# Quantised cross-attention with residual, followed by a layer-normalised gated feed-forward

A Trainium2 kernel in raw Bass, and a series of changes to it. Each change is traced through the code, then its result is given.

The attention block handles 16 tiles of 128 rows; on every engine `tile_loop` runs `body(0, True)` and then `body(t, False)` for t 1 to 15. Per head, the tensor engine fills four banks of a ring of seven score banks, the vector engine finds the maxima and the bias, the scalar engine writes exponentials into `prob`, and the sync engine transposes them into `probT`. The end of tile t (its last value group, `recip_rows`, `project`, `normalise`, `residual` and the store of `x1`) is issued inside the body of tile t + 1, or after the loop for tile 15. The pool engine repeats the query integers, spreads the softmax reciprocals, adds `bp` to `xres`, rounds the feed-forward weights and stores `x1`. Counting semaphores order all of this, because each engine runs its own stream and buffers such as `xres`, `x1`, `attnT`, `rsum` and `qs_dve` have a single slot.

## The inputs

The reference program's inputs, by name, type and shape:

~~~text
x: float32 [8, 256, 512]
ctx_2048: float32 [8, 256, 512]
L0_xattn_Wq: float32 [512, 512]
L0_xattn_bq: float32 [512]
L0_xattn_Wkv: float32 [512, 1024]
L0_xattn_bkv: float32 [1024]
L0_xattn_Wp: float32 [512, 512]
L0_xattn_bp: float32 [512]
L0_ffn_w_gating: float32 [2, 512, 2048]
L0_ffn_w_linear: float32 [2048, 512]
~~~

## The kernel

This version passes the check below. Parts that the changes do not touch are left out, as marked.

~~~python
import concourse.bass as bass
from concourse import mybir
from contextlib import ExitStack
import math
FP32 = mybir.dt.float32
BF16 = mybir.dt.bfloat16
FP16 = mybir.dt.float16
FP8 = mybir.dt.float8e4
U8 = mybir.dt.uint8
ALU = mybir.AluOpType
ACT = mybir.ActivationFunctionType
AX_X = mybir.AxisListType.X
P = 128
T = 2048
D = 512
H = 16
HD = D // H
NT = T // P
DC = D // P
F = 2048
BANK = 512
PARTS = 3
GROUP = 4
NG = H // GROUP
RING = 7
UNITS = T // BANK
PBUF = 4
ROUND = 12582912.0
LN255 = math.log(255.0)
SCALE = float(1.0 / math.sqrt(HD))
EPS = 1e-5
E4M3_SHIFT = float(2 ** 20)
E4M3_LEAST = 24576.0
def wait(eng, sem, value):
    if isinstance(value, int) and value <= 0:
        return
    eng.wait_ge(sem, value)
def carry(eng, passed):
    eng.sem_inc(passed, 1)
def projections(nc, x2, c2, A_Wq, A_bq, A_Wkv, A_bkv, keep):
    k3T, vint, vsum, vscale, qint, stats, ident = keep
    ctx = ExitStack()
    with ctx:
        sb = lambda name, shape, dt: ctx.enter_context(nc.sbuf_tensor(name, shape, dt))
        pb = lambda name: ctx.enter_context(nc.psum_tensor(name, [P, BANK], FP32))
        sem = lambda name: ctx.enter_context(nc.semaphore(name))
# ... lines 47 to 78 left out
        ps_q = [pb(f"ps_q{i}") for i in range(2)]
        s_wkv, s_wq, s_bias = sem("wkv_in"), sem("wq_in"), sem("biases_in")
        s_ctx = [sem(f"ctx_in{i}") for i in range(2)]
        s_x = [sem(f"x_in{i}") for i in range(2)]
# ... lines 83 to 98 left out
        s_vdiv, s_vint, s_vpair, s_vsum = sem("v_divided"), sem("v_rounded"), sem("v_pair_sums"), sem("v_block_sums")
        s_stat, s_qkept, s_passed = sem("q_stats"), sem("q_scale_kept"), sem("passed")
        def tiles(body, last=None):
            def run(eng, first, more):
                for p in range(2):
                    body(0, p, p)
# ... lines 105 to 108 left out
        with nc.Block() as block:
            @block.sync
            def _(sp):
                for p in range(2):
                    sp.dma_start(ctx_in[:, p, :], c2[p * P:(p + 1) * P, :]).then_inc(s_ctx[p], 16)
                    sp.dma_start(x_in[:, p, :], x2[p * P:(p + 1) * P, :]).then_inc(s_x[p], 16)
                    if p == 0:
                        sp.dma_start(Wq[:, :, :], A_Wq.rearrange("(c p) n -> p c n", p=P)).then_inc(s_wq, 16)
                def kT(i, n, p):
                    sp.wait_ge(s_klo, n + 1)
                    carry(sp, s_passed)
                    sp.dma_start(k3T[:, :, bass.ds(n * P, P)],
                                 krep[:, p, :, :, :].rearrange("t h a d -> t (h a d)"),
                                 transpose=True).then_inc(s_kT[p], 16)
                with sp.Fori(0, NT // 2 - 1) as i:
                    for p in range(2):
                        n = i * 2 + p
                        sp.wait_ge(s_ctxT_ps, n + 1)
                        carry(sp, s_passed)
                        sp.dma_start(ctx_in[:, p, :], c2[bass.ds((n + 2) * P, P), :]).then_inc(s_ctx[p], 16)
                        sp.wait_ge(s_xT_ps, n + 1)
                        carry(sp, s_passed)
                        sp.dma_start(x_in[:, p, :], x2[bass.ds((n + 2) * P, P), :]).then_inc(s_x[p], 16)
                        kT(i, n, p)
                for p in range(2):
# ... lines 134 to 145 left out
            def _(act):
                act.dma_start(Wkv[:, :, :], A_Wkv.rearrange("(c p) n -> p c n", p=P)).then_inc(s_wkv, 16)
                act.dma_start(bk[:, :], A_bkv[0:D].partition_broadcast(P)).then_inc(s_bias, 16)
                act.dma_start(bv[:, :], A_bkv[D:2 * D].partition_broadcast(P)).then_inc(s_bias, 16)
                act.dma_start(bq[:, :], A_bq.partition_broadcast(P)).then_inc(s_bias, 16)
                def body(i, n, p):
                    act.wait_ge(s_var, n + 1)
                    wait(act, s_rstd, n)
                    nc.scalar.activation(std[:, :], mv[:, 1:2], ACT.Sqrt).then_inc(s_std, 1)
                    act.wait_ge(s_ctxT_ps, n + 1)
                    wait(act, s_v_ps, n - 1)
                    nc.scalar.copy(ctxT[:, p, :, :], ps_ctxT[:, :].rearrange("p (c t) -> p c t", c=DC)).then_inc(s_ctxT, 1)
                    act.wait_ge(s_xT_ps, n + 1)
                    wait(act, s_q_ps, n - 1)
                    nc.scalar.copy(xT[:, p, :, :], ps_xT[:, :].rearrange("p (c t) -> p c t", c=DC)).then_inc(s_xT, 1)
                    act.wait_ge(s_kval, n + 1)
                    wait(act, s_kT[p], 16 * i)
                    if isinstance(n, int) and n < 2:
                        act.wait_ge(s_krep0, 1)
                    nc.scalar.copy(krep[:, p, :, 0, :], kf[:, :, :]).then_inc(s_khi, 1)
                    act.wait_ge(s_krest, n + 1)
                    nc.scalar.copy(krep[:, p, :, 1, :], kf[:, :, :]).then_inc(s_kmid, 1)
# ... lines 168 to 182 left out
                def body(i, n, p):
                    pe.wait_ge(s_ctx[p], 16 * (i + 1))
                    wait(pe, s_ctxT, n)
                    for c in range(DC):
                        last = nc.tensor.transpose(ps_ctxT[:, c * P:(c + 1) * P], ctx_in[:, p, c * P:(c + 1) * P], ident[:, :])
                    last.then_inc(s_ctxT_ps, 1)
                    pe.wait_ge(s_xn, n + 1)
                    wait(pe, s_xT, n)
                    for c in range(DC):
                        last = nc.tensor.transpose(ps_xT[:, c * P:(c + 1) * P], x_in[:, p, c * P:(c + 1) * P], ident[:, :])
                    last.then_inc(s_xT_ps, 1)
                    if isinstance(n, int) and n == 0:
                        pe.wait_ge(s_wq, 16)
                        pe.wait_ge(s_wkv, 16)
                    else:
                        q_product(n - 1, 1 - p)
                    pe.wait_ge(s_ctxT, n + 1)
                    wait(pe, s_kf, n - 1)
                    for c in range(DC):
                        last = nc.tensor.matmul(ps_k[p][:, :], ctxT[:, p, c, :], Wkv[:, c, 0:D],
                                                start=(c == 0), stop=(c == DC - 1))
                    last.then_inc(s_k_ps, 1)
                    wait(pe, s_vf, n - 1)
                    for c in range(DC):
                        last = nc.tensor.matmul(ps_v[p][:, :], ctxT[:, p, c, :], Wkv[:, c, D:2 * D],
                                                start=(c == 0), stop=(c == DC - 1))
                    last.then_inc(s_v_ps, 1)
# ... lines 210 to 225 left out
            def _(dve):
                dve.wait_ge(s_bias, 48)
                nc.vector.tensor_scalar(bq[:, :], bq[:, :], SCALE, None, ALU.mult).then_inc(s_bq, 1)
                dve.wait_ge(s_bq, 1)
                def q_quantise(n, p):
# ... lines 231 to 240 left out
                    nc.vector.reciprocal(qrecip[:, :], qscale[:, :]).then_inc(s_qrecip, 1)
                    nc.vector.tensor_copy(stats[:, bass.ds(n, 1), 0, :].rearrange("p a h -> p (a h)"), qscale[:, :]).then_inc(s_qkept, 1)
                    dve.wait_ge(s_qrecip, n + 1)
                    nc.vector.tensor_tensor(qf[:, :, :], qf[:, :, :], qrecip[:, :].unsqueeze(2).broadcast_to([P, H, HD]),
                                            ALU.mult).then_inc(s_qdiv, 1)
                    dve.wait_ge(s_qdiv, n + 1)
                    nc.vector.tensor_scalar(qint[:, bass.ds(n * D, D)], qflat, ROUND, -ROUND,
                                            ALU.add, ALU.add).then_inc(s_qint, 1)
                    dve.wait_ge(s_qint, n + 1)
                    dve.wait_ge(s_qkept, n + 1)
                def body(i, n, p):
                    dve.wait_ge(s_x[p], 16 * (i + 1))
                    nc.vector.bn_stats(bn[:, :], x_in[:, p, :]).then_inc(s_bn, 1)
                    dve.wait_ge(s_bn, n + 1)
                    carry(dve, s_passed)
                    nc.vector.bn_aggr(mv[:, :], bn[:, :]).then_inc(s_mv, 1)
                    dve.wait_ge(s_mv, n + 1)
                    nc.vector.tensor_scalar(mv[:, 1:2], mv[:, 1:2], EPS, None, ALU.add).then_inc(s_var, 1)
                    dve.wait_ge(s_std, n + 1)
                    nc.vector.reciprocal(rstd[:, :], std[:, :]).then_inc(s_rstd, 1)
                    dve.wait_ge(s_rstd, n + 1)
                    nc.vector.tensor_scalar(x_in[:, p, :], x_in[:, p, :], mv[:, 0:1], rstd[:, :],
                                            ALU.subtract, ALU.mult).then_inc(s_xn, 1)
                    dve.wait_ge(s_xn, n + 1)
                    if not (isinstance(n, int) and n == 0):
                        q_quantise(n - 1, 1 - p)
                    kflat = kf[:, :, :].rearrange("p h d -> p (h d)")
                    dve.wait_ge(s_k_ps, n + 1)
                    wait(dve, s_klo, n)
                    nc.vector.tensor_tensor(kflat, ps_k[p][:, :], bk[:, :], ALU.add).then_inc(s_kf, 1)
                    dve.wait_ge(s_kf, n + 1)
                    nc.vector.tensor_reduce(kmax[:, :], kf[:, :, :], axis=AX_X, op=ALU.max,
                                            apply_absolute_value=True).then_inc(s_kmax, 1)
                    dve.wait_ge(s_kmax, n + 1)
                    nc.vector.tensor_scalar(kscale[:, :], kmax[:, :], 1.0 / 127.0, 1e-8, ALU.mult, ALU.max).then_inc(s_kscale, 1)
                    dve.wait_ge(s_kscale, n + 1)
                    nc.vector.reciprocal(krecip[:, :], kscale[:, :]).then_inc(s_krecip, 1)
                    dve.wait_ge(s_krecip, n + 1)
                    nc.vector.tensor_tensor(kf[:, :, :], kf[:, :, :], krecip[:, :].unsqueeze(2).broadcast_to([P, H, HD]),
                                            ALU.mult).then_inc(s_kdiv, 1)
                    dve.wait_ge(s_kdiv, n + 1)
                    nc.vector.tensor_scalar(kflat, kflat, ROUND, -ROUND, ALU.add, ALU.add).then_inc(s_kround, 1)
                    dve.wait_ge(s_kround, n + 1)
                    nc.vector.tensor_tensor(kf[:, :, :], kf[:, :, :], kscale[:, :].unsqueeze(2).broadcast_to([P, H, HD]),
                                            ALU.mult).then_inc(s_kval, 1)
                    dve.wait_ge(s_v_ps, n + 1)
                    nc.vector.tensor_tensor(Vf[:, bass.ds(n, 1), :].rearrange("p a d -> p (a d)"), ps_v[p][:, :],
                                            bv[:, :], ALU.add).then_inc(s_vf, 1)
                    dve.wait_ge(s_khi, n + 1)
                    nc.vector.tensor_tensor(kf[:, :, :], kf[:, :, :], krep[:, p, :, 0, :], ALU.subtract).then_inc(s_krest, 1)
                    dve.wait_ge(s_kmid, n + 1)
                    nc.vector.tensor_tensor(krep[:, p, :, 2, :], kf[:, :, :], krep[:, p, :, 1, :], ALU.subtract).then_inc(s_klo, 1)
# ... lines 293 to 329 left out
def attention(nc, x2, A_Wp, A_bp, A_wg, A_wl, x1_d, wg_d, wl_d, keep, x1_mv):
    k3T, vint, vsum, vscale, qint, stats, ident = keep
    WG = 2 * D * F // P // NT
    WL = F * D // P // NT
    WC = WG + WL
# ... lines 335 to 339 left out
    with ctx:
        sb = lambda name, shape, dt: ctx.enter_context(nc.sbuf_tensor(name, shape, dt))
        sem = lambda name: ctx.enter_context(nc.semaphore(name))
# ... lines 343 to 347 left out
        bp = sb("bp", [P, D], FP32)
        xres = sb("xres", [P, D], FP32)
        x1 = sb("x1", [P, D], FP32)
        attn = sb("attn", [P, DC, P], FP32)
        attnT = sb("attnT", [P, DC, P], FP32)
        rsum = sb("rsum", [P, H, HD], FP32)
        minus = sb("minus", [P, P], FP16)
        qs_act = sb("qs_act", [P, H], FP32)
        qs_dve = sb("qs_dve", [P, 2, H], FP32)
        max4 = sb("max4", [P, 2, UNITS], FP32)
        junk4 = sb("junk4", [P, 2, UNITS], FP32)
        bias = sb("bias", [P, 4], FP32)
        parts = sb("parts", [P, H, UNITS], FP32)
        total = sb("total", [P, H], FP32)
        rtotal = sb("rtotal", [P, H], FP32)
        bn = sb("bn2", [P, 6], FP32)
        mv = sb("mv2", [P, 2], FP32)
        w_neg = sb("w_neg", [P, WC], FP32)
        w_in = sb("w_in", [P, WC], FP32)
        w_sig = sb("w_sig", [P, WC], FP32)
        w_out = sb("w_out", [P, WC], BF16)
        ps = ctx.enter_context(nc.psum_tensor("scores", [P, RING * BANK], FP32))
        pm = ctx.enter_context(nc.psum_tensor("misc", [P, BANK], FP32))
        low = prob[:, :, :].rearrange("p b k -> p (b k)").bitcast(U8).rearrange("p (b k two) -> p b k two", b=PBUF, two=2)
        s_scores = sem("scores_ready")
        s_umax, s_bias = sem("unit_max"), sem("bias_ready")
        s_exp = sem("exp_written")
        s_pT = [sem(f"prob_transposed{i}") for i in range(PBUF)]
        s_qrep, s_q3T, s_qrep0 = sem("q_repeated"), sem("q_transposed"), sem("qrep_cleared")
        s_qsa, s_qsd = sem("q_scales_act"), sem("q_scales_dve")
        s_pv, s_attn = sem("pv_in_psum"), sem("attn_copied")
        s_total, s_rtotal, s_rsum = sem("softmax_sums"), sem("softmax_recips"), sem("recips_spread")
        s_R, s_attnT = sem("recip_rows_in_psum"), sem("attn_normalised")
        s_proj, s_x1 = sem("projection_in_psum"), sem("x1_ready")
        s_xres, s_xb, s_x1out = sem("x_in_again"), sem("x_biased"), sem("x1_stored")
        s_bn, s_mv, s_kept = sem("bn2_done"), sem("mean_var2"), sem("moments_kept")
        s_wabs = sem("w_abs")
        s_win, s_wsig, s_wsum, s_wr, s_wout = (sem("w_loaded"), sem("w_sigma"), sem("w_summed"),
                                               sem("w_rounded"), sem("w_stored"))
        s_Wp, s_bp, s_const, s_go, s_passed = sem("Wp_in"), sem("bp_in"), sem("constants"), sem("prob_filled"), sem("passed_b")
        def tile_loop(eng, body):
            body(0, True)
            with eng.Fori(1, NT) as t:
                body(t, False)
        def bank_free(unit):
            if unit >= RING:
                return 0, (unit - RING) // 2 + 1
            before = max(v for v in range(H * UNITS) if v % RING == unit % RING)
            return 1, before // 2 + 1
        with nc.Block() as block:
            @block.sync
            def _(sp):
                sp.dma_start(Wp[:, :, :], A_Wp.rearrange("(c p) n -> p c n", p=P)).then_inc(s_Wp, 16)
                sp.dma_start(bp[:, :], A_bp.partition_broadcast(P)).then_inc(s_bp, 16)
                def q_transpose(count, g):
                    wait(sp, s_q3T, 16 * count)
                    carry(sp, s_passed)
                    sp.dma_start(q3T[:, g * GROUP:(g + 1) * GROUP, :],
                                 qrep[:, g * GROUP:(g + 1) * GROUP, :, :].rearrange("t h a d -> t (h a d)"),
                                 transpose=True).then_inc(s_q3T, 16)
                sp.wait_ge(s_qrep, 1)
                for g in range(NG):
                    q_transpose(g, g)
                def body(t, first):
                    for h in range(H):
                        g, j = h // GROUP, h % GROUP
                        if h == 12:
                            if not first:
                                sp.wait_ge(s_x1, t)
                                carry(sp, s_passed)
                            sp.dma_start(xres[:, :], x2[bass.ds(t * P, P), :]).then_inc(s_xres, 16)
                        sp.wait_ge(s_exp, t * (2 * H) + 2 * (h + 1))
                        carry(sp, s_passed)
                        wait(sp, s_pv, t * NG + g - 1)
                        carry(sp, s_passed)
                        sp.dma_start(probT[:, g % 2, :, j, :], prob[:, h % PBUF, :], transpose=True).then_inc(s_pT[h % PBUF], 16)
                        if j == GROUP - 1:
                            sp.wait_ge(s_scores, t * (H * UNITS) + (h + 1) * UNITS)
                            carry(sp, s_passed)
                            if g == 0:
                                sp.wait_ge(s_qrep, t + 2)
                                carry(sp, s_passed)
                            q_transpose(t * NG + NG + g, g)
                tile_loop(sp, body)
                sp.wait_ge(s_q3T, 16 * NG * (NT + 1))
            @block.gpsimd
            def _(pool):
                nc.gpsimd.memset(qrep[:, :, 3, :], 0.0).then_inc(s_qrep0, 1)
                nc.gpsimd.memset(minus[:, :], -1024.0).then_inc(s_const, 1)
                pool.wait_ge(s_qrep0, 1)
                def q_repeat(t):
                    src = qint[:, bass.ds(t * D, D)].rearrange("p (h d) -> p h d", h=H)
                    nc.gpsimd.tensor_copy(qrep[:, :, 0:3, :], src.unsqueeze(2).broadcast_to([P, H, PARTS, HD])).then_inc(s_qrep, 1)
                q_repeat(0)
                pool.wait_ge(s_bp, 16)
                def spread(t):
                    pool.wait_ge(s_rtotal, t * NG + NG)
                    carry(pool, s_passed)
                    nc.gpsimd.tensor_copy(rsum[:, :, :], rtotal[:, :].unsqueeze(2).broadcast_to([P, H, HD])).then_inc(s_rsum, 1)
                    pool.wait_ge(s_xres, 16 * (t + 1))
                    nc.gpsimd.tensor_tensor(xres[:, :], xres[:, :], bp[:, :], ALU.add).then_inc(s_xb, 1)
                def store(t):
                    pool.wait_ge(s_x1, t + 1)
                    pool.dma_start(x1_d[bass.ds(t * P, P), :], x1[:, :]).then_inc(s_x1out, 16)
                    pool.wait_ge(s_x1out, (t + 1) * 16)
                def body(t, first):
                    wait(pool, s_wsum, t)
                    pool.dma_start(w_in[:, 0:WG], wg_flat[bass.ds(t, 1), :, :].rearrange("a p c -> p (a c)")).then_inc(s_win, 16)
                    pool.dma_start(w_in[:, WG:WC], wl_flat[bass.ds(t, 1), :, :].rearrange("a p c -> p (a c)")).then_inc(s_win, 16)
                    pool.wait_ge(s_q3T, t * 64 + 64)
                    carry(pool, s_passed)
                    q_repeat(t + 1)
                    if not first:
                        spread(t - 1)
                    pool.wait_ge(s_win, t * 32 + 32)
                    carry(pool, s_passed)
                    nc.gpsimd.tensor_scalar(w_sig[:, :], w_in[:, :], E4M3_SHIFT, 0.0, ALU.mult, ALU.max).then_inc(s_wabs, 1)
                    nc.gpsimd.tensor_scalar(w_neg[:, :], w_in[:, :], -E4M3_SHIFT, 0.0, ALU.mult, ALU.max).then_inc(s_wabs, 1)
                    pool.wait_ge(s_wabs, t * 3 + 2)
                    nc.gpsimd.tensor_tensor(w_sig[:, :], w_sig[:, :], w_neg[:, :], ALU.add).then_inc(s_wabs, 1)
                    pool.wait_ge(s_wabs, t * 3 + 3)
                    carry(pool, s_passed)
                    nc.gpsimd.tensor_scalar(w_sig[:, :], w_sig[:, :], E4M3_LEAST, None, ALU.max).then_inc(s_wsig, 1)
                    pool.wait_ge(s_wsig, t + 1)
                    nc.gpsimd.tensor_tensor(w_in[:, :], w_in[:, :], w_sig[:, :], ALU.add).then_inc(s_wsum, 1)
                    pool.wait_ge(s_wsum, t + 1)
                    wait(pool, s_wout, t * 32)
                    nc.gpsimd.tensor_tensor(w_out[:, :], w_in[:, :], w_sig[:, :], ALU.subtract).then_inc(s_wr, 1)
                    pool.wait_ge(s_wr, t + 1)
                    pool.dma_start(wgd_flat[bass.ds(t, 1), :, :].rearrange("a p c -> p (a c)"), w_out[:, 0:WG]).then_inc(s_wout, 16)
                    pool.dma_start(wld_flat[bass.ds(t, 1), :, :].rearrange("a p c -> p (a c)"), w_out[:, WG:WC]).then_inc(s_wout, 16)
                    if not first:
                        store(t - 1)
                tile_loop(pool, body)
                spread(NT - 1)
                store(NT - 1)
                pool.wait_ge(s_x1out, 16 * NT)
                pool.wait_ge(s_wout, 32 * NT)
            @block.tensor
            def _(pe):
                def pv_part(t, g, c):
                    if c == 0:
                        for j in range(GROUP):
                            pe.wait_ge(s_pT[j], t * 64 + (g + 1) * 16)
                    nc.tensor.matmul(pm[:, 0:P], vsum[:, c, g * P:(g + 1) * P], minus[:, :], start=(c == 0), stop=False,
                                     skip_group_check=True)
                    for kb in range(4 * c, 4 * c + 4):
                        for j in range(GROUP):
                            last = nc.tensor.matmul(pm[j * HD:(j + 1) * HD, 0:P],
                                                    vint[:, kb, g * P + j * HD:g * P + (j + 1) * HD],
                                                    probT[:, g % 2, kb, j, :], start=False,
                                                    stop=(kb == NT - 1), skip_group_check=True)
                    if c == 3:
                        last.then_inc(s_pv, 1)
                def recip_rows(t):
                    pe.wait_ge(s_rsum, t + 1)
                    pe.wait_ge(s_attn, t * NG + NG)
                    for g in range(NG):
                        last = nc.tensor.matmul(pm[:, g * P:(g + 1) * P],
                                                rsum[:, g * GROUP:(g + 1) * GROUP, :].rearrange("p h d -> p (h d)"),
                                                ident[:, :], start=True, stop=True)
                    last.then_inc(s_R, 1)
                def project(t, c):
                    if c == 0:
                        pe.wait_ge(s_attnT, t + 1)
                    last = nc.tensor.matmul(pm[:, :], attnT[:, c, :], Wp[:, c, :], start=(c == 0), stop=(c == DC - 1),
                                            skip_group_check=True)
                    if c == DC - 1:
                        last.then_inc(s_proj, 1)
                def jobs(h, t, first):
                    if not first:
                        if h in (2, 3):
                            if h == 2:
                                pe.wait_ge(s_attn, t * NG - 1)
                            pv_part(t - 1, 3, 2 * h - 4)
                            pv_part(t - 1, 3, 2 * h - 3)
                        if h == 4:
                            recip_rows(t - 1)
                        if h in (5, 6, 7, 8):
                            project(t - 1, h - 5)
                    for g, at in ((0, 9), (1, 11), (2, 14)):
                        if h in (at, at + 1):
                            if h == at:
                                if g == 0:
                                    wait(pe, s_x1, t)
                                else:
                                    pe.wait_ge(s_attn, t * NG + g)
                            pv_part(t, g, 2 * (h - at))
                            pv_part(t, g, 2 * (h - at) + 1)
                def body(t, first):
                    for h in range(H):
                        if h % GROUP == 0:
                            pe.wait_ge(s_q3T, t * 64 + (h // GROUP + 1) * 16)
                        for u in range(UNITS):
                            unit = h * UNITS + u
                            back, halves_done = bank_free(unit)
                            if not (first and back):
                                pe.wait_ge(s_exp, (t - back) * (2 * H) + halves_done)
                            b = unit % RING
                            nc.tensor.matmul(ps[:, b * BANK:(b + 1) * BANK], q3T[0:PARTS * HD, h, :],
                                             k3T[0:PARTS * HD, h, u * BANK:(u + 1) * BANK],
                                             start=True, stop=True).then_inc(s_scores, 1)
                        jobs(h, t, first)
                pe.wait_ge(s_const, 1)
                pe.wait_ge(s_Wp, 16)
                tile_loop(pe, body)
                last = NT - 1
                pe.wait_ge(s_attn, last * NG + 3)
                for c in range(4):
                    pv_part(last, 3, c)
                recip_rows(last)
                for c in range(DC):
                    project(last, c)
            @block.vector
            def _(dve):
                nc.vector.memset(parts[:, :, :], 0.0).then_inc(s_go, 1)
                nc.vector.memset(prob[:, :, :], 1024.0).then_inc(s_go, 1)
                def totals(t, g):
                    hs = slice(g * GROUP, (g + 1) * GROUP)
                    dve.wait_ge(s_exp, t * (2 * H) + 2 * GROUP * (g + 1))
                    if g == 0:
                        wait(dve, s_rsum, t)
                    nc.vector.tensor_reduce(total[:, hs], parts[:, hs, :], axis=AX_X, op=ALU.add).then_inc(s_total, 1)
                    dve.wait_ge(s_total, t * NG + g + 1)
                    nc.vector.reciprocal(rtotal[:, hs], total[:, hs]).then_inc(s_rtotal, 1)
                def normalise(t):
                    dve.wait_ge(s_R, t + 1)
                    nc.vector.tensor_tensor(attnT[:, :, :], attn[:, :, :], pm[:, :].rearrange("p (c t) -> p c t", c=DC),
                                            ALU.mult).then_inc(s_attnT, 1)
                def residual(t):
                    dve.wait_ge(s_proj, t + 1)
                    dve.wait_ge(s_xb, t + 1)
                    nc.vector.tensor_tensor(x1[:, :], pm[:, :], xres[:, :], ALU.add).then_inc(s_x1, 1)
                    dve.wait_ge(s_x1, t + 1)
                    nc.vector.bn_stats(bn[:, :], x1[:, :]).then_inc(s_bn, 1)
                def moments(t):
                    dve.wait_ge(s_bn, t + 1)
                    carry(dve, s_passed)
                    nc.vector.bn_aggr(mv[:, :], bn[:, :]).then_inc(s_mv, 1)
                    dve.wait_ge(s_mv, t + 1)
                    nc.vector.tensor_copy(x1_mv[:, bass.ds(t, 1), :].rearrange("p a m -> p (a m)"), mv[:, :]).then_inc(s_kept, 1)
                def body(t, first):
                    wait(dve, s_bias, t * H)
                    nc.vector.tensor_copy(qs_dve[:, :, :], stats[:, bass.ds(t, 1), 1:3, :].rearrange("p a s h -> p (a s) h")).then_inc(s_qsd, 1)
                    for h in range(H):
                        for u in range(UNITS):
                            unit = h * UNITS + u
                            b = unit % RING
                            dve.wait_ge(s_scores, t * (H * UNITS) + unit + 1)
                            nc.vector.tensor_reduce(max4[:, h % 2, u:u + 1], ps[:, b * BANK:(b + 1) * BANK],
                                                    axis=AX_X, op=ALU.max).then_inc(s_umax, 1)
                        if h == 0:
                            dve.wait_ge(s_qsd, t + 1)
                        dve.wait_ge(s_umax, t * (H * UNITS) + (h + 1) * UNITS)
                        back = t * (2 * H) + 2 * (h - 3)
                        wait(dve, s_exp, back)
                        carry(dve, s_passed)
                        nc.vector.tensor_tensor_reduce(out=junk4[:, h % 2, :], in0=max4[:, h % 2, :],
                                                       in1=qs_dve[:, 1, h:h + 1].broadcast_to([P, UNITS]),
                                                       scale=qs_dve[:, 0, h:h + 1], scalar=3.0e38, op0=ALU.add, op1=ALU.min,
                                                       accum_out=bias[:, h % 4:h % 4 + 1]).then_inc(s_bias, 1)
                        if not first:
                            if h == 2:
                                totals(t - 1, 3)
                            if h == 5:
                                normalise(t - 1)
                            if h == 9:
                                residual(t - 1)
                            if h == 10:
                                moments(t - 1)
                        if h in (6, 10, 14):
                            totals(t, (h - 6) // 4)
                tile_loop(dve, body)
                last = NT - 1
                totals(last, 3)
                normalise(last)
                residual(last)
                moments(last)
                dve.wait_ge(s_kept, NT)
            @block.scalar
            def _(act):
                act.wait_ge(s_go, 2)
                def scaled(t, g):
                    act.wait_ge(s_pv, t * NG + g + 1)
                    if g == 0:
                        wait(act, s_attnT, t)
                    nc.scalar.activation(attn[:, g, :], pm[:, 0:P], ACT.Copy, scale=vscale[:, g:g + 1]).then_inc(s_attn, 1)
                def body(t, first):
                    wait(act, s_exp, t * (2 * H))
                    nc.scalar.copy(qs_act[:, :], stats[:, bass.ds(t, 1), 0, :].rearrange("p a h -> p (a h)")).then_inc(s_qsa, 1)
                    act.wait_ge(s_qsa, t + 1)
                    for h in range(H):
                        act.wait_ge(s_bias, t * H + h + 1)
                        wait(act, s_pT[h % PBUF], t * 64 + (h // PBUF) * 16)
                        if h % GROUP == 0:
                            wait(act, s_total, (t - 1) * NG + h // GROUP + 1)
                        for half in range(2):
                            unit = h * UNITS + 2 * half
                            b = unit % RING
                            steps = ((0, b, 2),) if b + 1 < RING else ((0, b, 1), (1, 0, 1))
                            for k, bank, banks in steps:
                                at = (2 * half + k) * BANK
                                last = nc.scalar.activation(low[:, h % PBUF, at:at + banks * BANK, 0],
                                                            ps[:, bank * BANK:(bank + banks) * BANK], ACT.Exp,
                                                            bias=bias[:, h % 4:h % 4 + 1], scale=qs_act[:, h:h + 1],
                                                            accum_out=parts[:, h, 2 * half + k:2 * half + k + 1])
                            last.then_inc(s_exp, 1)
                        if not first and h == 3:
                            scaled(t - 1, 3)
                        if h in (10, 12, 15):
                            scaled(t, {10: 0, 12: 1, 15: 2}[h])
                tile_loop(act, body)
                scaled(NT - 1, 3)
def ffn(nc, x1_d, wg_d, wl_d, out2, x1_mv):
    TC = BANK
    NC = T // TC
    TT = TC // P
    HT = F // P
    PIECES = HT // 2
    LAG = 3
    ctx = ExitStack()
    with ctx:
        sb = lambda name, shape, dt: ctx.enter_context(nc.sbuf_tensor(name, shape, dt))
        pb = lambda name: ctx.enter_context(nc.psum_tensor(name, [P, BANK], FP32))
        sem = lambda name: ctx.enter_context(nc.semaphore(name))
# ... lines 673 to 693 left out
        s_yT = [sem(f"y_transposed{i}") for i in range(2)]
        s_x1 = [sem(f"x1_in{i}") for i in range(NC)]
        s_var, s_std, s_rstd, s_y8, s_y16 = (sem("variance_eps2"), sem("std2_done"), sem("rstd2_done"),
                                             sem("y_rounded"), sem("y_bf16"))
# ... lines 698 to 702 left out
        with nc.Block() as block:
            def store(sp, c):
                sp.wait_ge(s_of, TT * (c + 1))
                sp.dma_start(out2[c * TC:(c + 1) * TC, :].rearrange("(a p) d -> p a d", p=P), of[:, :, :]).then_inc(s_store, 16)
            @block.sync
            def _(sp):
                for c in range(NC):
                    sp.dma_start(x1[:, c * TT:(c + 1) * TT, :],
                                 x1_d[c * TC:(c + 1) * TC, :].rearrange("(a p) d -> p a d", p=P)).then_inc(s_x1[c], 16)
                for t in range(NT):
                    sp.wait_ge(s_y16, t + 1)
# ... lines 714 to 719 left out
            def _(act):
# ... lines 721 to 728 left out
                nc.scalar.activation(std[:, :], x1_mv[:, :, 1], ACT.Sqrt).then_inc(s_std, 1)
                def body(c, first):
                    for h in range(HT):
                        n = c * HT + h
                        b = h % 2
                        act.wait_ge(s_g, n + 1)
                        wait(act, s_gelu, n - 1)
                        nc.scalar.copy(gate[:, b, :], ps_g[b][:, :]).then_inc(s_gate, 1)
                        act.wait_ge(s_gate, n + 1)
                        wait(act, s_prod, n - 1)
                        nc.scalar.activation(gelu[:, b, :], gate[:, b, :], ACT.Gelu_apprx_tanh).then_inc(s_gelu, 1)
                    for a in range(TT):
                        act.wait_ge(s_o, c * TT + a + 1)
                        wait(act, s_of, (c - 1) * TT + a + 1)
                        nc.scalar.copy(ob[:, a, :], ps_o[a][:, :]).then_inc(s_ob, 1)
# ... lines 744 to 747 left out
            def _(dve):
# ... lines 749 to 752 left out
                for t in range(NT):
                    if t % TT == 0:
                        dve.wait_ge(s_x1[t // TT], 16)
                    wait(dve, s_y16, t - 1)
                    nc.vector.tensor_scalar(y8[:, t % 2, :], x1[:, t, :], x1_mv[:, t, 0:1], rstd[:, t:t + 1],
# ... lines 758 to 760 left out
                    nc.vector.tensor_copy(y16[:, t % 2, :], y8[:, t % 2, :]).then_inc(s_y16, 1)
                def body(c, first, par=None):
                    for h in range(HT):
                        n = c * HT + h
                        b = h % 2
                        dve.wait_ge(s_u, n + 1)
                        nc.vector.tensor_copy(up[:, b, :], ps_u[b][:, :]).then_inc(s_up, 1)
                        dve.wait_ge(s_up, n + 1)
                        dve.wait_ge(s_gelu, n + 1)
                        nc.vector.tensor_tensor(act_b[:, b, :], gelu[:, b, :], up[:, b, :], ALU.mult).then_inc(s_prod, 1)
                        dve.wait_ge(s_prod, n + 1)
                        wait(dve, s_hid, n - 1)
                        nc.vector.tensor_scalar(sig[:, b, :], act_b[:, b, :], -E4M3_SHIFT, E4M3_LEAST,
                                                ALU.mult, ALU.max).then_inc(s_sig, 1)
                        dve.wait_ge(s_sig, 2 * n + 1)
                        nc.vector.scalar_tensor_tensor(out=sig[:, b, :], in0=act_b[:, b, :], scalar=E4M3_SHIFT,
                                                       in1=sig[:, b, :], op0=ALU.mult, op1=ALU.max).then_inc(s_sig, 1)
                        dve.wait_ge(s_sig, 2 * n + 2)
                        nc.vector.tensor_tensor(summed[:, b, :], act_b[:, b, :], sig[:, b, :], ALU.add).then_inc(s_sum, 1)
                    for a in range(TT):
                        dve.wait_ge(s_ob, c * TT + a + 1)
                        if a == 0:
                            wait(dve, s_store, c * 16)
                        nc.vector.tensor_tensor(of[:, a, :], ob[:, a, :], x1[:, c * TT + a, :], ALU.add).then_inc(s_of, 1)
# ... lines 785 to 787 left out
            def _(pool):
                def body(c, first):
                    for h in range(HT):
                        n = c * HT + h
                        pool.wait_ge(s_sum, n + 1)
                        wait(pool, s_lin, n - 3)
                        nc.gpsimd.tensor_tensor(hid[:, h % 4, :], summed[:, h % 2, :], sig[:, h % 2, :], ALU.subtract).then_inc(s_hid, 1)
# ... lines 795 to 798 left out
            def _(pe):
                def linear(c, h):
# ... lines 801 to 810 left out
                    else:
                        pe.wait_ge(s_o, (c + 1) * TT)
                        pe.sem_inc(s_lin, 1)
                def body(c, first):
                    for h in range(HT):
                        n = c * HT + h
                        b = h % 2
                        if h % 2 == 0 and c == 0:
                            pe.wait_ge(s_w[h // 2], 48)
                        if h == 0:
                            for i in range(2):
                                pe.wait_ge(s_yT[i], 16 * TT // 2 * (c + 1))
                        wait(pe, s_gate, n - 1)
                        for k in range(DC):
                            last = nc.tensor.matmul(ps_g[b][:, :], wg[:, 0, k, h * P:(h + 1) * P],
                                                    yT[:, k, c * TC:(c + 1) * TC], start=(k == 0), stop=(k == DC - 1))
                        last.then_inc(s_g, 1)
                        wait(pe, s_up, n - 1)
                        for k in range(DC):
                            last = nc.tensor.matmul(ps_u[b][:, :], wg[:, 1, k, h * P:(h + 1) * P],
                                                    yT[:, k, c * TC:(c + 1) * TC], start=(k == 0), stop=(k == DC - 1))
                        last.then_inc(s_u, 1)
                        if h >= LAG:
                            linear(c, h - LAG)
                    for h in range(HT - LAG, HT):
                        linear(c, h)
                for c in range(NC):
                    body(c, c == 0)
def build(nc, A_x, A_ctx, A_Wq, A_bq, A_Wkv, A_bkv, A_Wp, A_bp, A_wg, A_wl, out):
    x2 = A_x.rearrange("b s d -> (b s) d")
    c2 = A_ctx.rearrange("b s d -> (b s) d")
    out2 = out.rearrange("b s d -> (b s) d")
    x1_d = nc.dram_tensor("x1_scratch", (T, D), FP32, kind="Internal").ap()
    wg_d = nc.dram_tensor("wg_scratch", (2, D, F), BF16, kind="Internal").ap()
    wl_d = nc.dram_tensor("wl_scratch", (F, D), BF16, kind="Internal").ap()
    with nc.sbuf_tensor("x1_mv", [P, NT, 2], FP32) as x1_mv:
      ctx = ExitStack()
      with ctx:
        sb = lambda name, shape, dt: ctx.enter_context(nc.sbuf_tensor(name, shape, dt))
# ... lines 850 to 858 left out
        s_pad = ctx.enter_context(nc.semaphore("pad_cleared"))
        with nc.Block() as block:
            @block.vector
            def _(dve):
                nc.vector.memset(keep[4][:, NT * D:], 0.0).then_inc(s_pad, 1)
                dve.wait_ge(s_pad, 1)
        projections(nc, x2, c2, A_Wq, A_bq, A_Wkv, A_bkv, keep)
        attention(nc, x2, A_Wp, A_bp, A_wg, A_wl, x1_d, wg_d, wl_d, keep, x1_mv)
      ffn(nc, x1_d, wg_d, wl_d, out2, x1_mv)
_INS = ['x', 'ctx_2048', 'L0_xattn_Wq', 'L0_xattn_bq', 'L0_xattn_Wkv', 'L0_xattn_bkv', 'L0_xattn_Wp', 'L0_xattn_bp',
        'L0_ffn_w_gating', 'L0_ffn_w_linear']
def kernel(**inputs):
# ... lines 871 to 876 left out
    for name in _INS:
        a = _np.ascontiguousarray(inputs[name])
        arrays[f"in_{name}_dram"] = a
        args.append(nc.dram_tensor(f"in_{name}_dram", a.shape, _mybir.dt.from_np(a.dtype), kind="ExternalInput").ap())
    args.append(nc.dram_tensor("out_0_dram", (8, 256, 512), _mybir.dt.float32, kind="ExternalOutput").ap())
# ... lines 882 to 885 left out
~~~

## The check

Each version is built for the chip and then run in the instruction-level simulator with its race detector on. The run must end, and the outputs must be finite and agree with the reference within bounds. A version can fail by a data race (a PSUM bank conflict among them), a semaphore race, a deadlock, NaN or inf, wrong values, a read of memory that it has not written, or a refusal by the build. The simulator fills memory that was never written with NaN and refuses most reads of bytes that still belong to an earlier tile.

## Change 1, to the kernel above

~~~diff
--- before.py
+++ after.py
@@ -409,26 +409,24 @@
                 for g in range(NG):
                     q_transpose(g, g)
                 def body(t, first):
+                    if not first:
+                        wait(sp, s_x1, t - 1)
+                        carry(sp, s_passed)
+                        sp.dma_start(xres[:, :], x2[bass.ds((t - 1) * P, P), :]).then_inc(s_xres, 16)
                     for h in range(H):
                         g, j = h // GROUP, h % GROUP
-                        if h == 12:
-                            if not first:
-                                sp.wait_ge(s_x1, t)
-                                carry(sp, s_passed)
-                            sp.dma_start(xres[:, :], x2[bass.ds(t * P, P), :]).then_inc(s_xres, 16)
                         sp.wait_ge(s_exp, t * (2 * H) + 2 * (h + 1))
-                        carry(sp, s_passed)
                         wait(sp, s_pv, t * NG + g - 1)
                         carry(sp, s_passed)
                         sp.dma_start(probT[:, g % 2, :, j, :], prob[:, h % PBUF, :], transpose=True).then_inc(s_pT[h % PBUF], 16)
                         if j == GROUP - 1:
                             sp.wait_ge(s_scores, t * (H * UNITS) + (h + 1) * UNITS)
-                            carry(sp, s_passed)
                             if g == 0:
                                 sp.wait_ge(s_qrep, t + 2)
-                                carry(sp, s_passed)
                             q_transpose(t * NG + NG + g, g)
                 tile_loop(sp, body)
+                sp.wait_ge(s_x1, NT - 1)
+                sp.dma_start(xres[:, :], x2[(NT - 1) * P:NT * P, :]).then_inc(s_xres, 16)
                 sp.wait_ge(s_q3T, 16 * NG * (NT + 1))
             @block.gpsimd
             def _(pool):
~~~

The load of `xres` moves from `h == 12` to the head of the next tile's `body`, with a last load after `tile_loop`, and three `carry` calls go. Two things are to be checked: whether each load of `xres` follows the `residual` that read the previous tile and precedes the `spread` that counts it in `s_xres`, and whether each transpose stays ordered behind `s_exp`, `s_scores` and `s_qrep`.

The branch `if not first:` runs for t 1 to 15 and loads tiles 0 to 14; the line after `tile_loop` loads tile 15. That is sixteen loads and 256 counts. The load of tile t - 1 waits for `s_x1` at t - 1, which from t 2 on `residual(t - 2)` raises with the instruction that reads `xres`. That residual waited for `s_xb` at t - 1, so the in-place add was over as well. `spread(t - 1)` asks for 16t, exactly t loads. No circle closes: the sync engine arrives here after `s_exp` for head 15 of tile t - 1, and the vector engine issues that head's bias after `residual(t - 2)` at h 9.

`carry` only executes `eng.sem_inc(passed, 1)`. The Trainium skill's page on DMA bandwidth and descriptors says that the issuing sequencer performs semaphore waits before dispatch. `s_exp` stands ahead of the `probT` transpose, and `s_scores`, with `s_qrep` at g 0, ahead of the `q3T` transpose. All of them hold when the transpose is issued.

Verdict: it passes the check.

Result: the version passed the check.

## Change 2, on top of change 1

~~~diff
--- before.py
+++ after.py
@@ -416,13 +416,16 @@
                     for h in range(H):
                         g, j = h // GROUP, h % GROUP
                         sp.wait_ge(s_exp, t * (2 * H) + 2 * (h + 1))
+                        carry(sp, s_passed)
                         wait(sp, s_pv, t * NG + g - 1)
                         carry(sp, s_passed)
                         sp.dma_start(probT[:, g % 2, :, j, :], prob[:, h % PBUF, :], transpose=True).then_inc(s_pT[h % PBUF], 16)
                         if j == GROUP - 1:
                             sp.wait_ge(s_scores, t * (H * UNITS) + (h + 1) * UNITS)
+                            carry(sp, s_passed)
                             if g == 0:
                                 sp.wait_ge(s_qrep, t + 2)
+                                carry(sp, s_passed)
                             q_transpose(t * NG + NG + g, g)
                 tile_loop(sp, body)
                 sp.wait_ge(s_x1, NT - 1)
@@ -447,7 +450,6 @@
                 def store(t):
                     pool.wait_ge(s_x1, t + 1)
                     pool.dma_start(x1_d[bass.ds(t * P, P), :], x1[:, :]).then_inc(s_x1out, 16)
-                    pool.wait_ge(s_x1out, (t + 1) * 16)
                 def body(t, first):
                     wait(pool, s_wsum, t)
                     pool.dma_start(w_in[:, 0:WG], wg_flat[bass.ds(t, 1), :, :].rearrange("a p c -> p (a c)")).then_inc(s_win, 16)
@@ -570,11 +572,13 @@
                     nc.vector.reciprocal(rtotal[:, hs], total[:, hs]).then_inc(s_rtotal, 1)
                 def normalise(t):
                     dve.wait_ge(s_R, t + 1)
+                    wait(dve, s_proj, t)
                     nc.vector.tensor_tensor(attnT[:, :, :], attn[:, :, :], pm[:, :].rearrange("p (c t) -> p c t", c=DC),
                                             ALU.mult).then_inc(s_attnT, 1)
                 def residual(t):
                     dve.wait_ge(s_proj, t + 1)
                     dve.wait_ge(s_xb, t + 1)
+                    wait(dve, s_x1out, t * 16)
                     nc.vector.tensor_tensor(x1[:, :], pm[:, :], xres[:, :], ALU.add).then_inc(s_x1, 1)
                     dve.wait_ge(s_x1, t + 1)
                     nc.vector.bn_stats(bn[:, :], x1[:, :]).then_inc(s_bn, 1)
~~~

The three `carry` calls return, `store` no longer waits for its own DMA, and `normalise` and `residual` gain waits on `s_proj` and `s_x1out`. Two things are to be checked: whether the `s_x1out` wait in `residual` keeps `x1` unchanged until the previous tile's store has read it, and whether every count that the two new waits ask for is reached without waiting on the vector engine itself.

Each store adds 16 to `s_x1out`, and `residual(t)` now asks for 16t before it writes `x1`. `store(t)` waits for `s_x1` at t + 1, which `residual(t)` raises only after its own wait for 16t. One store is therefore in flight at a time, and 16t means that stores 0 to t - 1 have landed in full. The write of `x1` follows the read by `store(t - 1)`.

`store(t - 1)` is the last line of the pool's body(t). The pool's direct waits on the vector engine in that body are `s_rtotal` at 4t, from `totals(t - 1, 3)` at h 2 of body(t), and `s_x1` at t, from `residual(t - 1)` at h 9. Both precede `residual(t)`, which stands at h 9 of body(t + 1) or after the loop. `normalise(t)` asks for `s_proj` at t; `residual(t - 1)` waited for that same count earlier in the vector stream. Neither wait depends on a vector instruction behind it. The restored `carry` calls only increment `s_passed`.

Verdict: it passes the check.

Result: the version passed the check.

## Change 3, on top of change 2

~~~diff
--- before.py
+++ after.py
@@ -450,6 +450,7 @@
                 def store(t):
                     pool.wait_ge(s_x1, t + 1)
                     pool.dma_start(x1_d[bass.ds(t * P, P), :], x1[:, :]).then_inc(s_x1out, 16)
+                    pool.wait_ge(s_x1out, (t + 1) * 16)
                 def body(t, first):
                     wait(pool, s_wsum, t)
                     pool.dma_start(w_in[:, 0:WG], wg_flat[bass.ds(t, 1), :, :].rearrange("a p c -> p (a c)")).then_inc(s_win, 16)
@@ -572,13 +573,11 @@
                     nc.vector.reciprocal(rtotal[:, hs], total[:, hs]).then_inc(s_rtotal, 1)
                 def normalise(t):
                     dve.wait_ge(s_R, t + 1)
-                    wait(dve, s_proj, t)
                     nc.vector.tensor_tensor(attnT[:, :, :], attn[:, :, :], pm[:, :].rearrange("p (c t) -> p c t", c=DC),
                                             ALU.mult).then_inc(s_attnT, 1)
                 def residual(t):
                     dve.wait_ge(s_proj, t + 1)
                     dve.wait_ge(s_xb, t + 1)
-                    wait(dve, s_x1out, t * 16)
                     nc.vector.tensor_tensor(x1[:, :], pm[:, :], xres[:, :], ALU.add).then_inc(s_x1, 1)
                     dve.wait_ge(s_x1, t + 1)
                     nc.vector.bn_stats(bn[:, :], x1[:, :]).then_inc(s_bn, 1)
~~~

The wait on `s_x1out` returns to `store`, and the waits on `s_proj` in `normalise` and on `s_x1out` in `residual` are removed. Two things are to be checked: whether `s_xb` at `t + 1` implies that the store of tile `t - 1` has finished reading `x1`, and whether `s_R` at `t + 1` implies that `project` of tile `t - 1` has finished reading `attnT`.

In the pool's body(t) the last call is `store(t - 1)`, which again ends with a wait for `s_x1out` at 16t. The pool waits after every store, so one store is in flight and 16t counts t whole stores. The add in `spread(t)`, which raises `s_xb` to t + 1, comes later in the same stream, in body(t + 1) or after the loop for t 15. `dve.wait_ge(s_xb, t + 1)` in `residual(t)` therefore passes only once `store(t - 1)` has finished with `x1`.

`project(t - 1, c)` reads `attnT` at h 5 to 8 of the tensor engine's body(t), and its last matmul raises `s_proj` to t. `residual(t - 1)` waits for that count at h 9 of the vector body(t). `totals(t, 3)` follows it in the vector stream and supplies `s_rtotal` at 4t + 4. `spread(t)` needs that count before it raises `s_rsum` to t + 1, and `recip_rows(t)` needs `s_rsum` before it raises `s_R` to t + 1. So `s_R` at t + 1 stands behind the last read of `attnT`, and `normalise(t)` may overwrite it.

Verdict: it passes the check.

Result: the version passed the check.

## Change 4, on top of change 2

~~~diff
--- before.py
+++ after.py
@@ -443,6 +443,7 @@
                 pool.wait_ge(s_bp, 16)
                 def spread(t):
                     pool.wait_ge(s_rtotal, t * NG + NG)
+                    wait(pool, s_R, t)
                     carry(pool, s_passed)
                     nc.gpsimd.tensor_copy(rsum[:, :, :], rtotal[:, :].unsqueeze(2).broadcast_to([P, H, HD])).then_inc(s_rsum, 1)
                     pool.wait_ge(s_xres, 16 * (t + 1))
~~~

In `spread`, a wait on `s_R` for the previous tile is added between the wait on `s_rtotal` and the `carry`. Two things are to be checked: whether `recip_rows(t - 1)` can always raise `s_R` to `t` without needing anything the pool engine issues after this wait, and whether the copy into `rsum` remains ordered behind both the reciprocals in `rtotal` and the last read of `rsum`.

`recip_rows(t - 1)` runs at h 4 of the tensor engine's body(t). It needs `s_rsum` at t, raised by the copy in `spread(t - 1)`, and `s_attn` at 4t, raised by `scaled(t - 1, 3)` on the scalar engine. The queries of tile t were transposed behind `s_qrep` at t + 1, from `q_repeat(t)` in the pool's body(t - 1). All of this pool work precedes `spread(t)`. Moreover, `s_rtotal` at 4t + 4 needs `totals(t, 3)`, and the vector engine issues that after `normalise(t - 1)`, which waits for `s_R` at t. The new count is already there when the pool arrives, and at t 0 it is zero.

The copy reads `rtotal` and overwrites `rsum`. The wait for 4t + 4 still stands first and covers all four reciprocals of tile t. The last readers of `rsum` are the four matmuls of `recip_rows(t - 1)`, whose last one raises `s_R` to t. Both waits and the `carry` precede `nc.gpsimd.tensor_copy(rsum[:, :, :], ...)` in the pool stream, so the copy stays behind its source and its previous reader.

Verdict: it passes the check.

Result: the version passed the check.

## Change 5, on top of change 2

~~~diff
--- before.py
+++ after.py
@@ -443,6 +443,7 @@
                 pool.wait_ge(s_bp, 16)
                 def spread(t):
                     pool.wait_ge(s_rtotal, t * NG + NG)
+                    wait(pool, s_R, t)
                     carry(pool, s_passed)
                     nc.gpsimd.tensor_copy(rsum[:, :, :], rtotal[:, :].unsqueeze(2).broadcast_to([P, H, HD])).then_inc(s_rsum, 1)
                     pool.wait_ge(s_xres, 16 * (t + 1))
@@ -578,7 +579,6 @@
                 def residual(t):
                     dve.wait_ge(s_proj, t + 1)
                     dve.wait_ge(s_xb, t + 1)
-                    wait(dve, s_x1out, t * 16)
                     nc.vector.tensor_tensor(x1[:, :], pm[:, :], xres[:, :], ALU.add).then_inc(s_x1, 1)
                     dve.wait_ge(s_x1, t + 1)
                     nc.vector.bn_stats(bn[:, :], x1[:, :]).then_inc(s_bn, 1)
~~~

A wait on `s_R` is added in `spread`, and the wait on `s_x1out` in `residual` is removed. Two things are to be checked: whether the remaining waits keep `residual` from overwriting `x1` until the previous tile's store DMA has finished reading it, and whether `s_R` can reach `t` before `spread(t)` without depending on later pool work.

`store(t - 1)` closes the pool's body(t): it waits for `s_x1` at t, issues the DMA that reads `x1`, and returns. In this block `s_x1out` is now waited for only by `pool.wait_ge(s_x1out, 16 * NT)` after the loop. The pool goes on to body(t + 1), where `spread(t)` raises `s_xb` to t + 1. `residual(t)` waits for `s_proj` and `s_xb` at t + 1 and then overwrites `x1`. `s_xb` shows only that the store was issued. The Trainium skill's DMA page gives the full completion count as the sign that a transfer is over, and `residual(t)` requires none of it. At t 1 the vector engine may write `x1` while `store(0)` still reads it for `x1_d`.

`s_R` at t does arrive: `s_rtotal` at 4t + 4 follows `normalise(t - 1)`, which waited for it, and `recip_rows(t - 1)` needs from this engine only work issued before `spread(t)`. That count comes from the tensor engine, which does not wait for the store, so it adds no order for `x1`. The write and the DMA's read race.

Verdict: it fails with a data race.

Result: the version failed with a data race.

~~~text
RaceCondition: Single-core race (core 0)
WRITE(x1) without proper synchronization with prior op READ(x1) that updates x1_stored to 16, but this WRITE only waited on x1_stored >= 0. The prior op is SDMA packets on SWDGE queue 0 (qPoolDynamic) engines 0,1,2,3,4,5,6,7,8,9,10,11,12,13,14,15 (#8 on engine 0).
Prior Instruction I-1077 :  PL DMACopy out=[dt.float32@x1_scratch_set:R[Pool_tmp_1075][[512, 128], [1, 512]], R64[Pool_bcreg1_lo:Pool_bcreg1_hi]] in=[dt.float32@x1_set:[[512, 128], [1, 512]], R64[Pool_bcreg1_lo:Pool_bcreg1_hi]] queue=qPoolDynamic mode=Copy oob_is_err=True cce_op=AluOpType.bypass single_packet=False ant_dge_precooked=False  update:S[x1_stored]+=16
[cut]
~~~

## Change 6, to the kernel above

~~~diff
--- before.py
+++ after.py
@@ -577,6 +577,7 @@
                 def residual(t):
                     dve.wait_ge(s_proj, t + 1)
                     dve.wait_ge(s_xb, t + 1)
+                    wait(dve, s_x1out, t * 16)
                     nc.vector.tensor_tensor(x1[:, :], pm[:, :], xres[:, :], ALU.add).then_inc(s_x1, 1)
                     dve.wait_ge(s_x1, t + 1)
                     nc.vector.bn_stats(bn[:, :], x1[:, :]).then_inc(s_bn, 1)
@@ -587,7 +588,6 @@
                     dve.wait_ge(s_mv, t + 1)
                     nc.vector.tensor_copy(x1_mv[:, bass.ds(t, 1), :].rearrange("p a m -> p (a m)"), mv[:, :]).then_inc(s_kept, 1)
                 def body(t, first):
-                    wait(dve, s_bias, t * H)
                     nc.vector.tensor_copy(qs_dve[:, :, :], stats[:, bass.ds(t, 1), 1:3, :].rearrange("p a s h -> p (a s) h")).then_inc(s_qsd, 1)
                     for h in range(H):
                         for u in range(UNITS):
~~~

A wait on `s_x1out` is added in `residual`, and the wait on `s_bias` before the copy into `qs_dve` at the head of the vector `body` is removed. Two things are to be checked: whether the copy into `qs_dve` stays ordered behind the previous tile's last `tensor_tensor_reduce` that reads it, and whether the stores that the `s_x1out` wait counts are always issued without needing this `residual`.

The copy at the head of `body` overwrites all of `qs_dve`. Its readers are the sixteen `tensor_tensor_reduce` instructions of a tile, which take `qs_dve[:, 1, h:h + 1]` and `qs_dve[:, 0, h:h + 1]`. At h 15 of tile t - 1 that instruction raises `s_bias` to 16t, and no branch issues vector work after it, so the copy of tile t comes next. The last waits before it are `s_umax` at 64t, which counts the maxima ahead of the reduce, and `s_exp` for heads through 11. Neither covers the reduce of head 15. The Trainium skill's VectorE page says that an instruction which is not held may start before earlier ones finish. These operands span 128 partitions and start in one quadrant, so the copy is not held. Its write of `qs_dve` has no semaphore order behind that read.

The other place holds. `residual(t)` asks for 16t, and the pool reaches that in `store(t - 1)`, which needs `s_x1` at t from `residual(t - 1)` and waits for its own DMA before `spread(t)`. The unordered copy remains a race.

Verdict: it fails with a data race.

Result: the version failed with a data race.

~~~text
RaceCondition: Single-core race (core 0)
WRITE(qs_dve) without proper synchronization with prior op READ(qs_dve) which is DVE instruction #474, but this WRITE is only synchronized with DVE instructions through #473.
Prior Instruction I-2263 : DVE TENSOR_TENSOR_REDUCE_ADD_MIN out=[dt.float32@junk4_set+4:[[8, 128], [1, 4]], dt.float32@bias_set+3:[[4, 128], [1, 1]]] in=[dt.float32@max4_set+4:[[8, 128], [1, 4]], dt.float32@qs_dve_set+31:[[32, 128], [0, 4]], 300000000000000000000000000000000000000, dt.float32@qs_dve_set+15:[[32, 128], [1, 1]]] isa_opcode=174 verify=True op_name=TENSOR_TENSOR_REDUCE_ADD_MIN rd1_en=True subdim=0 shape=CustomDveShape.TTSS imm2=0.0 row=1 perf_max=0 stateful=False 
[cut]
~~~
